# A change to a kernel

A Trainium2 kernel in raw Bass. Each change is traced through the code before it is run; then its result is given, and at the end why.

## The inputs

From the reference program:

~~~python
kernel_name = 'mk_vit_tower_d1_tok_img2048_r4_af148f'
~~~

The reference program's inputs, by name, type and shape:

~~~text
x: float32 [8, 256, 64, 2]
L0_tok_log_dt: float32 [256]
L0_tok_log_w_real: float32 [256, 64]
L0_tok_w_imag: float32 [256, 64]
L0_attn_w_q: float32 [512, 2048]
L0_attn_w_k: float32 [512, 512]
L0_attn_w_v: float32 [512, 512]
L0_attn_w_o: float32 [2048, 512]
L0_ffn_select_weight: float32 [8, 512, 8]
L0_ffn_select_mean_diff: float32 [8, 512]
L0_ffn_imp_center: float32 [8]
L0_ffn_imp_slope: float32 [8]
L0_ffn_lora_update: float32 [8, 512, 8]
L0_ffn_lora_degen: float32 [8, 512, 8]
L0_ffn_bias_w: float32 [8, 512]
L0_ffn_debias_w: float32 [8, 512]
~~~

## The kernel

This version passes the check below. Parts that the changes do not touch are left out, as marked.

~~~python
from contextlib import ExitStack
import numpy as np
import concourse.bass as bass
from concourse import mybir
F32 = mybir.dt.float32
F32R = mybir.dt.float32r
I32 = mybir.dt.int32
ALU = mybir.AluOpType
ACT = mybir.ActivationFunctionType
AX = mybir.AxisListType
P = 128
NB = 8
S = 256
D = 512
NS = 64
NH, NKV, HD = 16, 4, 128
NG = NKV
# ... lines 18 to 24 stand in the diff
LE = 8
TYPES = 3
NQ = 16
QH8 = P // NQ
HALF_Q = NQ // 2
# ... lines 30 to 33 left out
ROUND = 1.5 * 2.0 ** 23
# ... lines 35 to 52 left out
NCK = KC + QH
# ... lines 54 to 61 left out
RUNS = [
    [(1, 2), (2, 5), (5, 6), (6, 7), (7, 8)],
    [(0, 1), (1, 6), (6, 7), (7, 8)],
# ... lines 65 to 78 stand in the diff
    return g == 0 and at <= 4
def needs_ffn(g, at):
    return g == NG - 1 and at >= 2
def needs_norm2(g, at):
    return g == NG - 1 and at >= 1
# ... lines 84 to 89 stand in the diff
        def sem(name):
            return top.enter_context(nc.semaphore(name))
        def sb(name, shape, dt=F32, stack=top):
            return stack.enter_context(nc.sbuf_tensor(name, shape, dt))
        quad = top.enter_context(nc.psum_tensor("bank_quad", [P, 4, 512], F32))
        banks = [quad[:, k, :] for k in range(4)]
        pair = top.enter_context(nc.psum_tensor("bank_pair", [P, 2, 512], F32))
        banks += [pair[:, k, :] for k in range(2)]
        banks += [top.enter_context(nc.psum_tensor(f"bank{k}", [P, 512], F32)) for k in range(6, 8)]
# ... lines 99 to 103 left out
        wk = sb("w_hi", [P, KC, WC], F32R)
        wl = sb("w_lo", [P, KC, WC], F32R)
        raw = sb("raw", [P, 2, WC])
        cst = sb("cst", [P, C_ALL])
        cosT = cst[:, C_COS:C_COS + S]
        sinT = cst[:, C_SIN:C_SIN + S]
# ... lines 110 to 119 stand in the diff
        mixer = ExitStack()
        vtab = sb("vtab", [P, NQ, 2, 64], F32, mixer)
        vrot = sb("vrot", [P, NQ, 2, 64], F32, mixer)
# ... lines 123 to 137 left out
        bt = [sb(f"bt{k}", [P, 2, QH8, 64], F32, mixer) for k in range(2)]
        g1 = [sb(f"g1{k}", [P, 2, QH8, 64], F32, mixer) for k in range(2)]
# ... lines 140 to 145 stand in the diff
        small.close()
# ... lines 147 to 157 left out
        half = sb("half", [P, P], F32, scratch)
# ... lines 159 to 189 left out
        xt_h = sb("xt_hi", [P, NB, KC, S], F32R)
        xt_l = sb("xt_lo", [P, NB, KC, S], F32R)
        woh = sb("wo_hi", [P, QH, D], F32R)
        wol = sb("wo_lo", [P, QH, D], F32R)
        kq = sb("kq", [P, 1 + QH, S])
        kh = sb("kq_hi", [P, S + QH * P], F32R)
        kl = sb("kq_lo", [P, S + QH * P], F32R)
        sw = sb("swap", [P, 1 + QH, S])
# ... lines 198 to 204 stand in the diff
        otl = sb("ot_lo", [P, QH, S], F32R)
        norm_mem = sb("norm_mem", [P, 2 * TT * D])
        xn = norm_mem[:, 0:TT * D].rearrange("p (t d) -> p t d", t=TT)
        xnt = norm_mem[:, TT * D:2 * TT * D].rearrange("p (k s) -> p k s", k=KC)
        stats = sb("stats", [P, TT, 6])
# ... lines 210 to 216 stand in the diff
        def norm_set(m):
            return norm_sets[m - (2 * NB - 4)] if isinstance(m, int) and m > 2 * NB - 4 else norm_sets[0]
        pw = vtab[:].rearrange("p q r e -> p (q r e)")[:, 0:KC * FC].rearrange("p (k f) -> p k f", k=KC)
        left = [banks[6 + k][:, 0:4 * 64] for k in range(2)]
        left_c = [banks[6 + k][:, 4 * 64:5 * 64] for k in range(2)]
        def raw_slot(n):
            if n < NCK:
# ... lines 224 to 230 stand in the diff
            return raw[:, k, 0:width] if k < 2 else norm_mem[:, (k - 2) * WC:(k - 2) * WC + width]
        def dve_splits(n):
            return n >= NCK and n % NCK == KC - 1
        def wait_split(engine, n):
            by_dve = sum(dve_splits(m) for m in range(n + 1))
            engine.wait_ge(w_lo, n + 1 - by_dve)
            if by_dve:
                engine.wait_ge(w_lo_dve, by_dve)
        def raw_turn(n):
            return sum(raw_slot(m) == raw_slot(n) for m in range(n + 1))
        cst_in, par_in, mix_in, gate_in = sem("cst_in"), sem("par_in"), sem("mix_in"), sem("gate_in")
        raw_in = [sem(f"raw_in{k}") for k in range(6)]
# ... lines 243 to 248 left out
        left_ready, t2_done = sem("left_ready"), sem("t2_done")
        b_ready, edges, g1_ready, g2_ready, mixed, evac, xd_out = (
            sem("b_ready"), sem("b_edges"), sem("g1_ready"), sem("g2_ready"), sem("mixed_ready"), sem("evacuated"),
            [sem("xd_out0"), sem("xd_out1")])
        x_first, x_second, x_third, x_rest = sem("x_first"), sem("x_second"), sem("x_third"), sem("x_rest")
        pw_done, cw_mm, cw_done = sem("pw_done"), sem("cw_mm"), sem("cw_done")
        ln_st, ln_var, ln_pool, ln_rstd, xn_ready = (
            sem("ln_stats"), sem("ln_var"), sem("ln_pool"), sem("ln_rstd"), sem("xn_ready"))
        xt_ready, xt_hi, xt_lo = sem("xt_ready"), sem("xt_hi_done"), sem("xt_lo_done")
        proj, swapped, kq_cos, rot_sin, kq_rot, kq_hi, kq_lo = (
            sem("proj_ready"), sem("swapped"), sem("kq_cos"), sem("rot_sin"), sem("kq_rotated"), sem("kq_hi_done"),
            sem("kq_lo_done"))
# ... lines 261 to 267 stand in the diff
            sem("f_ready"), sem("f_read"), sem("gate_chain"), sem("gate_exp"), sem("m_ready"))
        xn_scaled, xn_added, x7_added = sem("xn_scaled"), sem("xn_added"), sem("last_xn_added")
# ... lines 270 to 275 stand in the diff
            engine.wait_ge(signal, value)
# ... lines 277 to 281 left out
        def _(sp):
            sp.dma_start(lg[:, 0, :], log_dt.rearrange("(hh h) -> hh h", hh=2).unsqueeze(1).to_broadcast(
                [2, NS, P])).then_inc(par_in, 16)
            sp.dma_start(wim[:], w_im).then_inc(wim_in, 16)
            sp.dma_start(cst[:], consts).then_inc(cst_in, 16)
            def load_raw(n):
                g, k = divmod(n, NCK)
                before = [m for m in range(n) if raw_slot(m) == raw_slot(n)]
                if before:
# ... lines 291 to 297 stand in the diff
            for hh in range(2):
                rows, cols = slice(hh * NS, (hh + 1) * NS), slice(hh * P, (hh + 1) * P)
                sp.dma_start(cre[rows].rearrange("p q e -> p (q e)"),
                             mix_c[0:NS, cols, :].rearrange("p h c -> p (h c)")).then_inc(mix_in, 16)
# ... lines 302 to 309 stand in the diff
            rows = x_dram.rearrange("(hh q m t) c (a j) -> q hh (t c a) m j", hh=2, q=NQ, t=2, j=64)
            with sp.Fori(0, NQ // 2) as it:
                for s in range(2):
                    sp.wait_ge(evac, it * 2 + (s + 1))
                    for hh in range(2):
                        sp.dma_start(rows[it * 2 + s, hh], st[s][:, hh, :, :]).then_inc(xd_out[s], 16)
            for s in range(2):
                sp.wait_ge(xd_out[s], 16 * 2 * (NQ // 2))
            tokens_in = x_dram.rearrange("(t p) c d -> p t c d", t=TT)
            sp.dma_start(x[:, :, 0, :], tokens_in[:, :, 0, :]).then_inc(x_first, 16)
            sp.dma_start(x[:, :, 1, :], tokens_in[:, :, 1, :]).then_inc(x_second, 16)
            sp.dma_start(x[:, :, 2, :], tokens_in[:, :, 2, :]).then_inc(x_third, 16)
            load_raw(KC)
# ... lines 323 to 330 stand in the diff
                    sp.dma_start(out[bb, t * P:(t + 1) * P, :], x[:, t, bb, :]).then_inc(stored, 16)
            for k, bb in enumerate((NB - 1, NB - 2)):
                for t in range(TT):
                    sp.wait_ge(out_ready, 2 * (NB - 2 + k) + t + 1)
                    sp.dma_start(out[bb, t * P:(t + 1) * P, :], x[:, t, bb, :]).then_inc(stored, 16)
            sp.wait_ge(stored, 16 * NB * TT)
        @block.gpsimd
        def _(pool):
            def split_lo(n):
# ... lines 340 to 346 stand in the diff
            def chunk(q, s):
# ... lines 348 to 377 left out
            second = slice(HALF_Q, NQ)
# ... lines 379 to 405 left out
            def rotate_sin(s, j):
                view, table, _, _ = rope_view(j)
# ... lines 408 to 442 left out
            def step(g, b, at):
# ... lines 444 to 485 left out
        def _(act):
# ... lines 487 to 493 stand in the diff
                split_hi(n)
# ... lines 495 to 575 left out
            nc.scalar.activation(cw[:], banks[7][:, 0:FC], ACT.Copy).then_inc(cw_done, 1)
            nc.scalar.activation(rinv[:, 0:1], cst[:, 0:1], ACT.Exp)
            def xt1(b):
                for q in range(2):
                    act.wait_ge(xt_ready, b * 2 + (q + 1))
                    nc.scalar.activation(xt_h[:, b, 2 * q:2 * q + 2, :].rearrange("p k s -> p (k s)"),
                                         banks[5 + q][:], ACT.Copy).then_inc(xt_hi, 1)
            def xt2(bb, first_bank=5):
                for q in range(2):
# ... lines 585 to 603 stand in the diff
                    act.wait_ge(kq_rot, s * 3 + (j + 1))
# ... lines 605 to 613 stand in the diff
            round_kq(0, (0,))
            split_hi(KC)
# ... lines 616 to 623 stand in the diff
                z = (mem or norm_set(NB + bb))["z"]
                nc.scalar.activation(z, z, ACT.Exp, scale=-1.0).then_inc(e_ready, 1)
            def mt_evac(bb):
                act.wait_ge(mt_ready, bb + 1)
                nc.scalar.activation(mt[:], banks[7][0:MC, 0:S], ACT.Copy).then_inc(mt_done, 1)
# ... lines 629 to 636 left out
            def round_probs(i):
# ... lines 638 to 652 stand in the diff
                    xt2(b - 2, 3)
                swap(i + 1, (1, 2))
# ... lines 655 to 658 left out
                if g < NG - 1 and at == NB - 2:
                    act.wait_ge(proj, (8 * (g + 1)) * 3)
                    for k in range(KC):
                        split_hi((g + 1) * NCK + k)
                if at == 0:
# ... lines 664 to 671 stand in the diff
            swap(1, (1,))
# ... lines 673 to 683 stand in the diff
            last = NG * NB - 1
# ... lines 685 to 691 stand in the diff
                for t in range(TT):
                    nc.scalar.activation(mem["xn"][:, t, :], mem["xn"][:, t, :], ACT.Copy,
# ... lines 694 to 696 left out
            for t in range(TT):
                act.wait_ge(xt_ready, 2 * (2 * NB - 1) + t + 1)
                nc.scalar.activation(xnt[:, :, t * P:(t + 1) * P], banks[3 + t][:].rearrange("p (k s) -> p k s", k=KC),
                                     ACT.Copy).then_inc(xt_hi, 1)
# ... lines 701 to 708 left out
        def _(dve):
# ... lines 710 to 740 left out
            def reduce_angles(k, src):
                step = ROUND / LE ** k
# ... lines 743 to 823 left out
            for lo, hi in ((1, TURN_AT), (TURN_AT, NQ // 2)):
# ... lines 825 to 830 left out
                with dve.Fori(lo, hi) as it:
                    for s in range(2):
                        dve.wait_ge(mixed, it * 2 + (s - 1))
# ... lines 834 to 844 stand in the diff
                v.tensor_tensor(row[:, 64:72], mean, mean, ALU.mult)
                v.tensor_tensor(row[:, 72:FC].rearrange("p (n h) -> p n h", n=NE), upd,
                                dbs[:, k, :].unsqueeze(2).to_broadcast([P, NE, HE]), ALU.mult).then_inc(pw_done, 1)
            dve.wait_ge(x_first, 16)
            def norm_stat(src, t):
                v.bn_stats(stats[:, t, :], src(t)).then_inc(ln_st, 1)
# ... lines 851 to 874 left out
            def xt_rest(b):
                for q in range(2):
                    dve.wait_ge(xt_hi, b * 2 + (q + 1))
# ... lines 878 to 886 stand in the diff
                view, _, _, _ = rope_view(j)
# ... lines 888 to 897 stand in the diff
# ... lines 898 to 900 left out
            def kq_rest(s, j):
                _, _, part, flat = rope_view(j)
                dve.wait_ge(kq_hi, s * 3 + (j + 1))
                v.tensor_tensor(flat(kl), part(kq), flat(kh).bitcast(F32), ALU.subtract).then_inc(kq_lo, 1)
# ... lines 905 to 953 left out
            def gates(bb, mem=None, tiles=TT):
# ... lines 955 to 957 left out
                one_minus, best, first = mem["one_minus"], mem["best"], mem["first"]
# ... lines 959 to 970 left out
                v.tensor_tensor(mm[:, :, 0:64].rearrange("p t (n h) -> p t n h", n=NE),
                                mem["gm"].rearrange("p t (n h) -> p t n h", n=NE),
                                onehot.unsqueeze(3).to_broadcast([P, tiles, NE, HE]), ALU.mult).then_inc(m_ready, 1)
                assert n[0] == GATE, n
            def finish(bb, in_banks=(5, 6), tiles=range(TT)):
                mem = norm_set(NB + bb)
                last_batch = isinstance(bb, int) and bb == NB - 1
                for t in tiles:
# ... lines 979 to 982 left out
# ... lines 983 to 995 stand in the diff
                        n = 2 * j + t
                        last = v.tensor_tensor_reduce(out=sm[:, j, cols], in0=banks[3 + j][:, cols], in1=m,
                                                      scale=-SCALE, scalar=3.0e38, op0=ALU.add, op1=ALU.min,
                                                      accum_out=mx[:, n:n + 1])
# ... lines 1000 to 1007 stand in the diff
                    v.reciprocal(rinv[:, 4 * k:4 * k + 4], rsum[:, 4 * k:4 * k + 4]).then_inc(r_ready, 1)
            def probs_rest(i):
                for j in range(3):
                    dve.wait_ge(pt_hi, i * 3 + (j + 1))
                    v.tensor_tensor(ptl[:, j, :], banks[5 + j][:], pth[:, j, :].bitcast(F32),
# ... lines 1013 to 1025 stand in the diff
                    xt_rest(b + 2)
                rope(i + 1, 1)
# ... lines 1028 to 1039 left out
                add_output(i - 1, (b - 1) if at else NB - 1, (0,))
# ... lines 1041 to 1056 stand in the diff
            rope(1, 1)
# ... lines 1058 to 1065 left out
            norm_apply(tokens(3), 3)
# ... lines 1067 to 1077 stand in the diff
            add_output(last - 1, NB - 2, (1,), 0)
            probs_rest(last)
            dve.wait_ge(x_added, 2 * last)
# ... lines 1081 to 1089 stand in the diff
            norm_stat(tokens(NB - 1), 0)
# ... lines 1091 to 1112 left out
        def _(pe):
            mmul = nc.tensor.matmul
            def split_product(dst, parts, start=True, stop=True):
                n = len(parts)
                for k, (lh, ll, rh, rl) in enumerate(parts):
                    mmul(dst, lh, rh, start=start and k == 0, stop=False, skip_group_check=True)
                    mmul(dst, ll, rh, start=False, stop=False, skip_group_check=True)
                    last = mmul(dst, lh, rl, start=False, stop=stop and k == n - 1, skip_group_check=True)
                return last
            def chunk(s):
                for m in range(QH8 // 2):
                    for k, (g, r) in enumerate(((g1, 0), (g1, 1), (g2, 0), (g2, 1))):
                        for t in range(2):
                            for hh in range(2):
                                rows = slice(hh * NS, (hh + 1) * NS)
# ... lines 1128 to 1162 left out
            def transpose_tokens(m, first_bank=5):
                normed = norm_set(m)["xn"]
                for q in range(2):
                    for k in range(2):
                        for t in range(TT):
                            col = (2 * q + k) * P
# ... lines 1169 to 1201 stand in the diff
                                start=k == 0, stop=k == KC - 1)
                return last
            def gate_product(bb, bank=0):
                gate_tile(0, bank)
                gate_tile(1, bank).then_inc(f_ready, 1)
# ... lines 1207 to 1219 left out
            def out_heads(t, bank, heads):
                parts = [(oth[:, h, t * P:(t + 1) * P], otl[:, h, t * P:(t + 1) * P], woh[:, h, :], wol[:, h, :])
                         for h in heads]
                return split_product(banks[bank][:], parts, start=heads[0] == 0, stop=heads[-1] == QH - 1)
            def out_product(i):
                for t in range(TT):
                    out_heads(t, 3 + t, range(QH)).then_inc(o_ready, 1)
# ... lines 1227 to 1232 left out
            first_tokens(0)
# ... lines 1234 to 1249 stand in the diff
                    if j == 0 and not (first or no_output):
# ... lines 1251 to 1255 left out
                    bank = banks[3 + j]
                    mmul(bank[:, 0:P], kq[:, 1 + j, 0:P], kq[:, 0, 0:P], start=True, stop=True, skip_group_check=True)
                    qs = slice(S + j * P, S + (j + 1) * P)
                    split_product(bank[:, P:3 * P], [(kh[:, qs], kl[:, qs], kh[:, 0:S], kl[:, 0:S])]).then_inc(s_ready, 1)
            def transpose_probs(i):
                for j in range(2):
                    pe.wait_ge(p_norm, i * 4 + (2 * j + 2))
                    for h in range(2):
                        for t in range(2):
                            last = nc.tensor.transpose(banks[5 + j][:, h * S + t * P:h * S + (t + 1) * P],
                                                       sm[:, 2 * j + h, t * P:(t + 1) * P], ident)
                    last.then_inc(tr_ready, 1)
# ... lines 1268 to 1279 stand in the diff
                                  start=False).then_inc(pv_ready, 1)
# ... lines 1281 to 1287 stand in the diff
                        transpose_tokens(b + 2)
                    if needs_finish(g, at):
                        pe.wait_ge(s_masked, i * 4 + 4)
                        update_product(b - 3)
                    if needs_ffn(g, at):
                        pe.wait_ge(xn_ready, b + (NB - 1))
                        pe.wait_ge(s_masked, i * 4 + 2)
# ... lines 1295 to 1300 stand in the diff
                        gate_product(b - 2)
                if g == 0 and at < NB - 1:
# ... lines 1303 to 1310 stand in the diff
                    pe.wait_ge(xt_lo, b * 2 + 6)
                transpose_probs(i)
                pe.wait_ge(s_masked, i * 4 + 4)
                pe.wait_ge(ot_lo, i * 2)
# ... lines 1315 to 1321 stand in the diff
                    pe.wait_ge(f_read, b - 1)
                attend(i)
                if needs_ffn(g, at):
                    update_rows(b - 2)
# ... lines 1326 to 1345 stand in the diff
            out_heads(0, 0, (0, 1))
# ... lines 1347 to 1356 left out
            pe.wait_ge(v_lo, last + 1)
# ... lines 1358 to 1364 stand in the diff
            out_heads(0, 3, (2, 3)).then_inc(o_ready, 1)
            out_heads(1, 4, range(QH)).then_inc(o_ready, 1)
# ... lines 1367 to 1397 left out
def kernel(x, L0_tok_log_dt, L0_tok_log_w_real, L0_tok_w_imag, L0_attn_w_q, L0_attn_w_k, L0_attn_w_v, L0_attn_w_o,
# ... lines 1399 to 1405 left out
    wq = a(L0_attn_w_q).reshape(KC, P, NG, QH * HD).transpose(2, 0, 1, 3)
    wk = a(L0_attn_w_k).reshape(KC, P, NG, HD).transpose(2, 0, 1, 3)
    wv = a(L0_attn_w_v).reshape(KC, P, NG, HD).transpose(2, 0, 1, 3)
    def chunks(w):
        return w.reshape(KC, P, -1).transpose(1, 0, 2)
    arrays = {
        "mix_c": by_row.reshape(P, S, NB),
        "mix_s": by_row[::-1].reshape(P, S, NB),
# ... lines 1414 to 1420 stand in the diff
                                  chunks(a(L0_ffn_lora_update).transpose(1, 0, 2))], axis=-1),
# ... lines 1422 to 1437 left out
~~~

## The check

Each version is built for the chip and then run in the instruction-level simulator with its race detector on. The run must end, and the outputs must be finite and agree with the reference within bounds. A version can fail by a data race, a semaphore race, a deadlock, NaN or inf, wrong values, a read of memory that it has not written, or a refusal by the build. The simulator fills memory that was never written with NaN and refuses most reads of bytes that still belong to an earlier tile.

## Change 1, to the kernel above

~~~diff
--- before.py
+++ after.py
@@ -18,7 +18,7 @@
 QH = NH // NKV
 KC = D // P
 TT = S // P
-WC = HD + HD + QH * HD
+WC = HD + 2 * HD + QH * HD
 NE, SE, HE = 8, 8, 8
 FC = NE * SE + NE + NE * HE
 MC = NE * HE + NE
@@ -65,14 +65,20 @@
     [(0, 1), (1, 6), (6, 7), (7, 8)],
     [(0, 1), (1, 2), (2, 3), (3, 7)],
 ]
-def steps(engine, body):
+def steps(engine, body, unrolled=()):
     for g in range(NG):
-        for lo, hi in RUNS[g]:
+        for lo, hi in [(b, b + 1) for b in range(RUNS[g][0][0], NB)] if g in unrolled else RUNS[g]:
             if hi - lo == 1:
                 body(g, lo, lo)
             else:
                 with engine.Fori(lo, hi) as b:
                     body(g, b, lo)
+def w_width(g):
+    return WC if g % 2 == 0 else WC - 2 * HD
+def key_bank(g, b):
+    return 7 if g % 2 == 0 or (isinstance(b, int) and b == 0) else 0
+def step_after(g, b, at):
+    return (g, b + 1) if at < NB - 1 else (g + 1, 0)
 def needs_xt(g, at):
     return g == 0 and at <= 5
 def needs_norm1(g, at):
@@ -84,6 +90,7 @@
 def needs_finish(g, at):
     return g == NG - 1 and at >= 3
 def tower(nc, mix_c, mix_s, log_dt, log_wr, w_im, w_qkv, w_o, w_gate, w_gmul, w_upd, centers, slopes, consts, out):
+    v_dram = nc.dram_tensor("later_v", [NB, P, S], F32, kind="Internal").ap()
     x_dram = nc.dram_tensor("mixed", [S, NB, D], F32, kind="Internal").ap()
     top = ExitStack()
     with top:
@@ -110,10 +117,10 @@
         mask = cst[:, C_MASK:C_MASK + 2 * P]
         ident = cst[:, C_ID:C_ID + P]
         ones = cst[:, C_ONES:C_ONES + P]
-        fw = sb("fw", [P, KC, FC])
-        dw = sb("dw", [MC, D])
+        fw = raw[:, 0, 0:KC * FC].rearrange("p (k f) -> p k f", k=KC)
+        mt = raw[0:MC, 0, KC * FC:KC * FC + S]
+        dw = raw[0:MC, 1, 0:D]
         cw = sb("cw", [P, FC])
-        dbs = sb("dbs", [P, KC, NE])
         spare = sb("spare", [1, 9])
         ctr = sb("ctr", [P, NE])
         slp = sb("slp", [P, NE])
@@ -140,6 +147,8 @@
         g2 = [sb(f"g2{k}", [P, 2, QH8, 64], F32, mixer) for k in range(2)]
         st = [sb(f"st{k}", [P, 2, QH8 // 2, 64], F32, mixer) for k in range(2)]
         raw_more = sb("raw_more", [P, 2, WC], F32, mixer)
+        fw_mix = sb("fw_mix", [P, KC, FC], F32, mixer)
+        dbs = sb("dbs", [P, KC, NE], F32, mixer)
         small = ExitStack()
         ang = sb("ang", [P, TYPES, P, LE], F32, small)
         rnd = sb("rnd", [P, TYPES, P, LE], F32, small)
@@ -198,7 +207,7 @@
         sm = sb("sm", [P, QH, 3 * P])
         pth = sb("pt_hi", [P, 3, 512], F32R)
         ptl = sb("pt_lo", [P, 3, 512], F32R)
-        vt = sb("vt", [P, S])
+        v_next = sb("v_next", [P, TT, HD])
         vh = sb("v_hi", [P, TT, HD], F32R)
         vl = sb("v_lo", [P, TT, HD], F32R)
         oth = sb("ot_hi", [P, QH, S], F32R)
@@ -210,7 +219,6 @@
         mx = sb("mx", [P, 2 * QH])
         rsum = sb("rsum", [P, 2 * QH])
         rinv = sb("rinv", [P, 2 * QH])
-        mt = sb("mt", [MC, S])
         norm_sets = [carve(sb("norm_set", [P, SET])[:])] + late_sets
         norm_sets[0]["xn"] = xn
         late_fifth["mv"], late_fifth["rstd"] = norm_sets[0]["mv"], norm_sets[0]["rstd"]
@@ -224,7 +232,7 @@
                 return n % 2 + (4 if 2 <= n < KC else 0)
             return (n - NCK) % 4
         def raw_chunk(n):
-            width = WC if n % NCK < KC else D
+            width = w_width(n // NCK) if n % NCK < KC else D
             k = raw_slot(n)
             if k >= 4:
                 return raw_more[:, k - 4, 0:width]
@@ -261,7 +269,8 @@
         s_ready, s_masked, p_exp, r_ready, p_norm = (
             sem("scores_ready"), sem("scores_masked"), sem("p_exp"), sem("rinv_ready"), sem("p_norm"))
         tr_ready, pt_hi, pt_lo = sem("tr_ready"), sem("pt_hi_done"), sem("pt_lo_done")
-        vt_ready, v_hi, v_lo = sem("vt_ready"), sem("v_hi_done"), sem("v_lo_done")
+        v_ready, v_hi, v_lo = sem("v_ready"), sem("v_hi_done"), sem("v_lo_done")
+        v_next_done, v_stored, v_loaded, ffn_in = sem("v_next_done"), sem("v_stored"), sem("v_loaded"), sem("ffn_in")
         pv_ready, ot_hi, ot_lo = sem("pv_ready"), sem("ot_hi_done"), sem("ot_lo_done")
         o_ready, x_added = sem("o_ready"), sem("x_added")
         f_ready, f_read, gate, e_ready, m_ready = (
@@ -270,6 +279,8 @@
         mt_ready, mt_done, d_ready, out_ready, stored = (
             sem("mt_ready"), sem("mt_done"), sem("d_ready"), sem("out_ready"), sem("stored"))
         block = top.enter_context(nc.Block())
+        def v_of(half):
+            return banks[0].rearrange("p (t c) -> p t c", t=TT)[:, :, half * HD:(half + 1) * HD]
         def d_turn(bb):
             return 2 * NB - 3 - bb if isinstance(bb, int) and bb >= NB - 2 else bb
         def wait_apart(engine, signal, value, slot):
@@ -291,7 +302,7 @@
                     wait_split(sp, before[-1])
                 elif n >= NCK:
                     sp.wait_ge(xt_ready, 2 * NB)
-                src = w_qkv[g, k] if k < KC else w_o[g, k - KC]
+                src = w_qkv[g, k, :, 0:w_width(g)] if k < KC else w_o[g, k - KC]
                 sp.dma_start(raw_chunk(n), src).then_inc(raw_in[raw_slot(n)], 16)
             for n in range(KC):
                 load_raw(n)
@@ -302,8 +313,7 @@
                 for r in range(2):
                     sp.dma_start(cim[rows, :, r, :],
                                  mix_s[0:NS, cols, :].rearrange("p (q h) c -> p q (h c)", q=NQ)).then_inc(mix_in, 16)
-            sp.dma_start(fw[:], w_gate).then_inc(gate_in, 16)
-            sp.dma_start(dw[:], w_upd).then_inc(gate_in, 16)
+            sp.dma_start(fw_mix[:], w_gate).then_inc(gate_in, 16)
             sp.dma_start(dbs[:], w_gmul).then_inc(gate_in, 16)
             sp.dma_start(ctr[:], centers.unsqueeze(0).to_broadcast([P, NE])).then_inc(gate_in, 16)
             sp.dma_start(slp[:], slopes.unsqueeze(0).to_broadcast([P, NE])).then_inc(gate_in, 16)
@@ -323,8 +333,42 @@
             load_raw(KC + 1)
             for t in range(TT):
                 sp.dma_start(x[:, t, 3:NB, :], tokens_in[:, t, 3:NB, :]).then_inc(x_rest, 16)
-            for n in range(KC + 2, NCK * NG):
-                load_raw(n)
+            later = v_next[:].rearrange("p t d -> p (t d)")
+            def store_v(g, b):
+                sp.wait_ge(v_next_done, (g // 2) * NB + b + 1)
+                sp.dma_start(v_dram[b], later).then_inc(v_stored, 16)
+            def load_v(g, b):
+                sp.wait_ge(v_stored, 16 * (g // 2 + 1) * NB)
+                if b:
+                    sp.wait_ge(v_lo, g * NB + b)
+                sp.dma_start(later, v_dram[b]).then_inc(v_loaded, 16)
+            def load_ffn():
+                wait_split(sp, NCK * NG - QH)
+                sp.dma_start(fw[:], w_gate).then_inc(ffn_in, 16)
+                wait_split(sp, NCK * NG - QH + 1)
+                sp.dma_start(dw[:], w_upd).then_inc(ffn_in, 16)
+            store_v(0, 0)
+            for g in range(NG):
+                for n in range(g * NCK + KC + (0 if g else 2), (g + 1) * NCK):
+                    load_raw(n)
+                if g % 2 == 0:
+                    for b in range(0 if g else 1, 2):
+                        store_v(g, b)
+                else:
+                    load_v(g, 1)
+                    load_v(g, 2)
+                if g < NG - 1:
+                    for n in range((g + 1) * NCK, (g + 1) * NCK + KC):
+                        load_raw(n)
+                else:
+                    load_ffn()
+                if g % 2 == 0:
+                    for b in range(2, NB):
+                        store_v(g, b)
+                    load_v(g + 1, 0)
+                else:
+                    for b in range(3, NB):
+                        load_v(g, b)
             with sp.Fori(0, NB - 2) as bb:
                 for t in range(TT):
                     sp.wait_ge(out_ready, bb * 2 + (t + 1))
@@ -340,7 +384,7 @@
                 k = n % NCK
                 pool.wait_ge(w_hi, n + 1)
                 if k < KC:
-                    hi, lo = wk[:, k, :], wl[:, k, :]
+                    hi, lo = wk[:, k, 0:w_width(n // NCK)], wl[:, k, 0:w_width(n // NCK)]
                 else:
                     hi, lo = woh[:, k - KC, :], wol[:, k - KC, :]
                 nc.gpsimd.tensor_tensor(lo, raw_chunk(n), hi.bitcast(F32), ALU.subtract).then_inc(w_lo, 1)
@@ -487,7 +531,7 @@
             def split_hi(n):
                 k = n % NCK
                 act.wait_ge(raw_in[raw_slot(n)], 16 * raw_turn(n))
-                dst = wk[:, k, :] if k < KC else woh[:, k - KC, :]
+                dst = wk[:, k, 0:w_width(n // NCK)] if k < KC else woh[:, k - KC, :]
                 nc.scalar.activation(dst, raw_chunk(n), ACT.Copy).then_inc(w_hi, 1)
             nc.scalar.dma_start(lg[:, 1, :], log_wr).then_inc(par_in, 16)
             for n in range(2):
@@ -585,19 +629,15 @@
                     act.wait_ge(xt_ready, bb * 2 + (2 * NB + q + 1))
                     nc.scalar.activation(xnt[:, 2 * q:2 * q + 2, :].rearrange("p k s -> p (k s)"),
                                          banks[first_bank + q][:], ACT.Copy).then_inc(xt_hi, 1)
-            def swap(s, parts=range(3)):
+            def swap(s, parts=range(3), keys=7):
                 for j in parts:
                     view, _, _, _ = rope_view(j)
                     act.wait_ge(proj, s * 3 + (j + 1))
                     if j == 0 and (not isinstance(s, int) or s):
                         act.wait_ge(kq_rot, s * 3)
-                        act.wait_ge(vt_ready, s)
-                    src = banks[j][:, 0:S] if j == 0 else banks[j][:].rearrange("p (h s) -> p h s", h=2)
+                    src = banks[keys][:, 0:S] if j == 0 else banks[j][:].rearrange("p (h s) -> p h s", h=2)
                     nc.scalar.activation(view(sw)[0:64], src[64:128], ACT.Copy)
-                    last = nc.scalar.activation(view(sw)[64:128], src[0:64], ACT.Copy)
-                    if j == 0:
-                        last = nc.scalar.activation(vt[:], banks[0][:, S:2 * S], ACT.Copy)
-                    last.then_inc(swapped, 1)
+                    nc.scalar.activation(view(sw)[64:128], src[0:64], ACT.Copy).then_inc(swapped, 1)
             def round_kq(s, parts=range(3)):
                 for j in parts:
                     _, _, part, flat = rope_view(j)
@@ -605,9 +645,21 @@
                     if j == 0 and (not isinstance(s, int) or s):
                         act.wait_ge(s_ready, s * 4)
                     nc.scalar.activation(flat(kh), part(kq), ACT.Copy).then_inc(kq_hi, 1)
-            def round_v(s, bank=2):
-                act.wait_ge(vt_ready, s + 1)
-                nc.scalar.activation(vh[:].rearrange("p t d -> p (t d)"), banks[bank][:, 0:S], ACT.Copy).then_inc(v_hi, 1)
+            def round_v(g, b):
+                if g % 2 == 0:
+                    act.wait_ge(v_ready, b + ((g // 2) * NB + 1))
+                    nc.scalar.activation(vh[:], v_of(0), ACT.Copy).then_inc(v_hi, 1)
+                else:
+                    act.wait_ge(v_loaded, b * 16 + 16 * ((g // 2) * NB + 1))
+                    nc.scalar.activation(vh[:], v_next[:], ACT.Copy).then_inc(v_hi, 1)
+            def keep_next_v(g, b):
+                if g % 2 == 0:
+                    act.wait_ge(v_ready, b + ((g // 2) * NB + 1))
+                    if g or not isinstance(b, int) or b:
+                        act.wait_ge(v_stored, b * 16 + 16 * (g // 2) * NB)
+                    if g and isinstance(b, int) and b == 0:
+                        act.wait_ge(v_lo, g * NB)
+                    nc.scalar.activation(v_next[:], v_of(1), ACT.Copy).then_inc(v_next_done, 1)
             xt1(0)
             swap(0, range(2))
             xt1(1)
@@ -616,8 +668,9 @@
             swap(0, (2,))
             round_kq(0, (1,))
             split_hi(KC + 1)
-            round_v(0, 7)
             round_kq(0, (2,))
+            round_v(0, 0)
+            keep_next_v(0, 0)
             swap(1, (0,))
             def gate_exp(bb, mem=None):
                 act.wait_ge(gate, bb * GATE + GATE_Z)
@@ -638,15 +691,16 @@
                 for j in range(3):
                     act.wait_ge(tr_ready, i * 3 + (j + 1))
                     nc.scalar.activation(pth[:, j, :], banks[5 + j][:], ACT.Copy).then_inc(pt_hi, 1)
-            def round_attn(i):
+            def round_attn(i, first_bank=1):
                 for j in range(2):
                     act.wait_ge(pv_ready, i * 2 + (j + 1))
                     nc.scalar.activation(oth[:, 2 * j:2 * j + 2, :].rearrange("p h s -> p (h s)"),
-                                         banks[j][:], ACT.Copy).then_inc(ot_hi, 1)
+                                         banks[first_bank + j][:], ACT.Copy).then_inc(ot_hi, 1)
             def step(g, b, at):
                 i = b + 8 * g
+                after = step_after(g, b, at)
                 exponents(i)
-                swap(i + 1, (0,))
+                swap(i + 1, (0,), key_bank(*after))
                 if needs_xt(g, at):
                     xt1(b + 2)
                 if needs_ffn(g, at):
@@ -664,8 +718,9 @@
                     act.wait_ge(o_ready, 8 * g * 2)
                     for k in range(KC, NCK):
                         split_hi(g * NCK + k)
+                keep_next_v(*after)
                 round_attn(i)
-                round_v(i + 1)
+                round_v(*after)
                 if needs_ffn(g, at):
                     mt_evac(b - 2)
             exponents(0)
@@ -673,11 +728,12 @@
             xt1(2)
             round_kq(1, (0,))
             round_probs(0)
+            swap(1, (2,))
             round_kq(1, (1,))
-            swap(1, (2,))
             round_kq(1, (2,))
+            keep_next_v(0, 1)
             round_attn(0)
-            round_v(1)
+            round_v(0, 1)
             for k in range(KC + 2, NCK):
                 split_hi(k)
             steps(act, step)
@@ -685,7 +741,7 @@
             exponents(last)
             xt2(NB - 3, 3)
             round_probs(last)
-            round_attn(last)
+            round_attn(last, 0)
             def scale_normed(bb):
                 mem = norm_set(NB + bb)
                 act.wait_ge(gate, bb * GATE + GATE_KEEP)
@@ -834,11 +890,11 @@
                         grid_b(s, it * 2 + s, it * 2 + s)
                         grid_g(s, it * 2 + s)
                         sum_b(s, it * 2 + s)
-            dve.wait_ge(gate_in, 80)
+            dve.wait_ge(gate_in, 64)
             for k in range(KC):
-                sel = fw[:, k, 0:NE * SE].rearrange("p (n s) -> p n s", n=NE)
-                mean = fw[:, k, NE * SE:NE * SE + NE]
-                upd = fw[:, k, NE * SE + NE:FC].rearrange("p (n h) -> p n h", n=NE)
+                sel = fw_mix[:, k, 0:NE * SE].rearrange("p (n s) -> p n s", n=NE)
+                mean = fw_mix[:, k, NE * SE:NE * SE + NE]
+                upd = fw_mix[:, k, NE * SE + NE:FC].rearrange("p (n h) -> p n h", n=NE)
                 row = pw[:, k, 0:FC]
                 v.tensor_tensor(row[:, 0:64].rearrange("p (n s) -> p n s", n=NE), sel,
                                 mean.unsqueeze(2).to_broadcast([P, NE, SE]), ALU.mult)
@@ -878,9 +934,9 @@
                     v.tensor_tensor(xt_l[:, b, 2 * q:2 * q + 2, :].rearrange("p k s -> p (k s)"), banks[5 + q][:],
                                     xt_h[:, b, 2 * q:2 * q + 2, :].rearrange("p k s -> p (k s)").bitcast(F32),
                                     ALU.subtract).then_inc(xt_lo, 1)
-            def rope(s, j):
+            def rope(s, j, keys=7):
                 view, table, _, _ = rope_view(j)
-                src = banks[j][:, 0:S] if j == 0 else banks[j][:].rearrange("p (h s) -> p h s", h=2)
+                src = banks[keys][:, 0:S] if j == 0 else banks[j][:].rearrange("p (h s) -> p h s", h=2)
                 dve.wait_ge(swapped, s * 3 + (j + 1))
                 v.tensor_tensor(view(kq), src, table(cosT), ALU.mult).then_inc(kq_cos, 1)
             def rope_add(s, j):
@@ -888,10 +944,10 @@
                 dve.wait_ge(rot_sin, s * 3 + (j + 1))
                 dve.wait_ge(kq_cos, s * 3 + (j + 1))
                 v.tensor_tensor(view(kq), view(kq), view(sw), ALU.add).then_inc(kq_rot, 1)
-            def v_rest(s, bank=2):
+            def v_rest(g, s):
                 dve.wait_ge(v_hi, s + 1)
-                v.tensor_tensor(vl[:].rearrange("p t d -> p (t d)"), banks[bank][:, 0:S],
-                                vh[:].rearrange("p t d -> p (t d)").bitcast(F32), ALU.subtract).then_inc(v_lo, 1)
+                v.tensor_tensor(vl[:], v_of(0) if g % 2 == 0 else v_next[:], vh[:].bitcast(F32),
+                                ALU.subtract).then_inc(v_lo, 1)
             norm_stats(tokens(0), 0)
             norm_apply(tokens(0), 0)
             xt_rest(0)
@@ -983,13 +1039,13 @@
                     dve.wait_ge(d_ready, d_turn(bb) * 2 + (t + 1))
                     v.scalar_tensor_tensor(x[:, t, bb, :], banks[in_banks[t]][:], mem["best"][:, t:t + 1],
                                            x[:, t, bb, :], ALU.mult, ALU.add).then_inc(out_ready, 1)
-            def attn_rest(i, j):
+            def attn_rest(i, j, first_bank=1):
                 dve.wait_ge(ot_hi, i * 2 + (j + 1))
                 hs = slice(2 * j, 2 * j + 2)
-                v.tensor_tensor(otl[:, hs, :].rearrange("p h s -> p (h s)"), banks[j][:],
+                v.tensor_tensor(otl[:, hs, :].rearrange("p h s -> p (h s)"), banks[first_bank + j][:],
                                 oth[:, hs, :].rearrange("p h s -> p (h s)").bitcast(F32),
                                 ALU.subtract).then_inc(ot_lo, 1)
-            def masked_scores(i, first=False, with_v=True):
+            def masked_scores(i, first=False, v_group=None):
                 for j in range(QH):
                     wait_apart(dve, s_ready, i * 4 + (j + 1), j)
                     for t, cols, m in ((0, slice(0, P), mask[:, P:2 * P]), (1, slice(P, 3 * P), mask)):
@@ -1000,8 +1056,8 @@
                     last.then_inc(s_masked, 1)
                     if j == 1 and not first:
                         attn_rest(i - 1, 1)
-                if with_v:
-                    v_rest(i)
+                if v_group is not None:
+                    v_rest(v_group, i)
             def reciprocals(i, halves=range(2)):
                 for k in halves:
                     dve.wait_ge(p_exp, i * 4 + (2 * k + 2))
@@ -1013,13 +1069,13 @@
                                     ALU.subtract).then_inc(pt_lo, 1)
             def step(g, b, at):
                 i = b + 8 * g
-                masked_scores(i)
+                masked_scores(i, v_group=g)
                 if needs_norm1(g, at):
                     norm_stats(tokens(b + 3), b + 3)
                 if needs_ffn(g, at):
                     norm_apply(tokens(b - 2), b + (NB - 2), second=True)
                 reciprocals(i)
-                rope(i + 1, 0)
+                rope(i + 1, 0, key_bank(*step_after(g, b, at)))
                 if needs_finish(g, at):
                     finish(b - 3)
                 if needs_xt(g, at):
@@ -1041,16 +1097,17 @@
                 if g < NG - 1 and at == NB - 2:
                     n = (g + 1) * NCK + KC - 1
                     dve.wait_ge(w_hi, n + 1)
-                    v.tensor_tensor(wl[:, KC - 1, :], raw_chunk(n), wk[:, KC - 1, :].bitcast(F32),
+                    cols = slice(0, w_width(g + 1))
+                    v.tensor_tensor(wl[:, KC - 1, cols], raw_chunk(n), wk[:, KC - 1, cols].bitcast(F32),
                                     ALU.subtract).then_inc(w_lo_dve, 1)
                 add_output(i - 1, (b - 1) if at else NB - 1, (1,))
                 if needs_norm2(g, at):
                     wait_apart(dve, x_added, i * 2, 5)
                     norm_stats(tokens(b - 1), b + (NB - 1))
                 attn_rest(i, 0)
-            masked_scores(0, True, False)
+            masked_scores(0, True)
             reciprocals(0, (0,))
-            v_rest(0, 7)
+            v_rest(0, 0)
             norm_apply(tokens(2), 2)
             reciprocals(0, (1,))
             rope(1, 0)
@@ -1067,11 +1124,11 @@
             attn_rest(0, 0)
             steps(dve, step)
             last = NG * NB - 1
-            masked_scores(last, with_v=False)
+            masked_scores(last)
             reciprocals(last, (0,))
             norm_apply(tokens(NB - 3), 2 * NB - 3, second=True)
             reciprocals(last, (1,))
-            v_rest(last)
+            v_rest(NG - 1, last)
             add_output(last - 1, NB - 2, (0,), 0)
             dve.wait_ge(x_added, 2 * last - 1)
             norm_stat(tokens(NB - 2), 0)
@@ -1081,9 +1138,9 @@
             norm_stat(tokens(NB - 2), 1)
             norm_collect(2 * NB - 2)
             gate_read(NB - 3, 2)
-            attn_rest(last, 0)
+            attn_rest(last, 0, 0)
             norm_apply(tokens(NB - 2), 2 * NB - 2, second=True)
-            attn_rest(last, 1)
+            attn_rest(last, 1, 0)
             gate_scores(NB - 3)
             add_output(last, NB - 1, (0,))
             dve.wait_ge(x_added, 2 * last + 1)
@@ -1169,33 +1226,37 @@
                             last = nc.tensor.transpose(banks[first_bank + q][:, k * S + t * P:k * S + (t + 1) * P],
                                                        normed[:, t, col:col + P], ident)
                     last.then_inc(xt_ready, 1)
-            def w_parts(b, c):
-                cols = slice(c * HD, (c + 1) * HD)
+            def w_parts(b, first):
+                cols = slice(first, first + HD)
                 return [(wk[:, k, cols], wl[:, k, cols], xt_h[:, b, k, :], xt_l[:, b, k, :]) for k in range(KC)]
-            def project_kv(b):
-                split_product(banks[0][:, 0:S], w_parts(b, 0))
-                split_product(banks[0][:, S:2 * S], w_parts(b, 1)).then_inc(proj, 1)
-            def project_q(b, j):
+            def project_k(g, b):
+                split_product(banks[key_bank(g, b)][:, 0:S], w_parts(b, 0)).then_inc(proj, 1)
+            def project_q(g, b, j):
                 for h in range(2):
-                    last = split_product(banks[1 + j][:, h * S:(h + 1) * S], w_parts(b, 2 + 2 * j + h))
+                    last = split_product(banks[1 + j][:, h * S:(h + 1) * S], w_parts(b, w_width(g) - (QH - 2 * j - h) * HD))
                 last.then_inc(proj, 1)
-            def project(s, b, after_kv, before_last):
+            def project_v(g, b):
+                cols = slice(HD, 3 * HD)
+                for t in range(TT):
+                    rows = slice(t * P, (t + 1) * P)
+                    last = split_product(banks[0][:, t * 2 * HD:(t + 1) * 2 * HD],
+                                         [(xt_h[:, b, k, rows], xt_l[:, b, k, rows], wk[:, k, cols], wl[:, k, cols])
+                                          for k in range(KC)])
+                last.then_inc(v_ready, 1)
+            def project(s, g, b, after_k, before_last):
+                if g % 2:
+                    pe.wait_ge(v_next_done, (g // 2 + 1) * NB)
+                project_k(g, b)
+                after_k()
                 pe.wait_ge(ot_lo, s * 2 - 3)
-                project_kv(b)
-                after_kv()
+                project_q(g, b, 0)
                 pe.wait_ge(ot_lo, s * 2 - 2)
-                project_q(b, 0)
-                pe.wait_ge(v_lo, s)
                 before_last()
-                project_q(b, 1)
-            def turn_v(bank):
-                for t in range(TT):
-                    last = nc.tensor.transpose(banks[bank][:, t * P:(t + 1) * P], vt[:, t * P:(t + 1) * P], ident)
-                last.then_inc(vt_ready, 1)
-            def transpose_v(s):
-                pe.wait_ge(swapped, s * 3 + 3)
-                pe.wait_ge(kq_cos, s * 3 + 3)
-                turn_v(2)
+                project_q(g, b, 1)
+                if g % 2 == 0:
+                    pe.wait_ge(v_lo, s)
+                    pe.wait_ge(v_next_done, b + (g // 2) * NB)
+                    project_v(g, b)
             def gate_tile(t, bank):
                 for k in range(KC):
                     last = mmul(banks[bank][:, t * S:t * S + FC], xnt[:, k, t * P:(t + 1) * P], fw[:, k, :],
@@ -1234,16 +1295,16 @@
             keep_warm(1)
             wait_split(pe, KC - 1)
             pe.wait_ge(xt_lo, 2)
-            project_kv(0)
-            project_q(0, 0)
+            pe.wait_ge(cw_done, 1)
+            project_k(0, 0)
+            project_q(0, 0, 0)
             first_tokens(1)
-            pe.wait_ge(swapped, 1)
-            turn_v(7)
-            project_q(0, 1)
+            project_q(0, 0, 1)
+            project_v(0, 0)
             pe.wait_ge(xt_lo, 4)
             pe.wait_ge(swapped, 1)
             pe.wait_ge(kq_cos, 1)
-            project_kv(1)
+            project_k(0, 1)
             def scores(i, first=False, no_output=False):
                 pe.wait_ge(kq_lo, i * 3 + 2)
                 for j in range(QH):
@@ -1268,12 +1329,12 @@
                 for h in range(QH):
                     last = nc.tensor.transpose(banks[7][:, h * P:(h + 1) * P], sm[:, h, 2 * P:3 * P], ident)
                 last.then_inc(tr_ready, 1)
-            def attend(i):
+            def attend(i, first_bank=1):
                 pe.wait_ge(pt_lo, i * 3 + 3)
                 pe.wait_ge(v_lo, i + 1)
                 for j in range(2):
-                    split_product(banks[j][:], [(vh[:, 0, :], vl[:, 0, :], pth[:, j, :], ptl[:, j, :])], stop=False)
-                    second = banks[j][:].rearrange("p (h s) -> p h s", h=2)[:, :, P:S]
+                    split_product(banks[first_bank + j][:], [(vh[:, 0, :], vl[:, 0, :], pth[:, j, :], ptl[:, j, :])], stop=False)
+                    second = banks[first_bank + j][:].rearrange("p (h s) -> p h s", h=2)[:, :, P:S]
                     cols = slice(j * S, (j + 1) * S)
                     split_product(second, [(vh[:, 1, :], vl[:, 1, :], pth[:, 2, cols].rearrange("p (h s) -> p h s", h=2),
                                             ptl[:, 2, cols].rearrange("p (h s) -> p h s", h=2))],
@@ -1281,7 +1342,7 @@
             def step(g, b, at):
                 i = b + 8 * g
                 scores(i, no_output=g == 0 and at == 1)
-                def after_kv():
+                def after_k():
                     if needs_xt(g, at):
                         pe.wait_ge(xn_ready, b + 3)
                         pe.wait_ge(s_masked, i * 4 + 4)
@@ -1295,6 +1356,8 @@
                         transpose_tokens(b + (NB - 2), 3)
                 def before_last():
                     if needs_ffn(g, at):
+                        if at == 2:
+                            pe.wait_ge(ffn_in, 32)
                         pe.wait_ge(xt_hi, b * 2 + (2 * NB - 2))
                         pe.wait_ge(swapped, i * 3 + 4)
                         pe.wait_ge(kq_cos, i * 3 + 4)
@@ -1303,8 +1366,10 @@
                     pe.wait_ge(xt_lo, b * 2 + 4)
                 if at == NB - 1:
                     wait_split(pe, (g + 1) * NCK + KC - 1)
-                project(i + 1, (b + 1) if at < NB - 1 else 0, after_kv, before_last)
+                project(i + 1, *step_after(g, b, at), after_k, before_last)
                 pe.wait_ge(pt_lo, i * 3)
+                pe.wait_ge(swapped, i * 3 + 4)
+                pe.wait_ge(kq_cos, i * 3 + 4)
                 if needs_finish(g, at):
                     pe.wait_ge(out_ready, b * 2 - 4)
                 if needs_xt(g, at):
@@ -1315,7 +1380,6 @@
                 if at == 1:
                     wait_split(pe, g * NCK + NCK - 1)
                 out_product(i - 1)
-                transpose_v(i + 1)
                 pe.wait_ge(swapped, i * 3 + 6)
                 pe.wait_ge(kq_cos, i * 3 + 6)
                 if needs_ffn(g, at):
@@ -1326,20 +1390,23 @@
             scores(0, first=True)
             pe.wait_ge(kq_cos, 2)
             pe.wait_ge(swapped, 2)
-            project_q(1, 0)
+            project_q(0, 1, 0)
             pe.wait_ge(xn_ready, 3)
             pe.wait_ge(s_masked, 4)
             transpose_tokens(2)
-            project_q(1, 1)
+            project_q(0, 1, 1)
+            pe.wait_ge(v_lo, 1)
+            pe.wait_ge(v_next_done, 1)
+            project_v(0, 1)
             pe.wait_ge(xt_lo, 6)
-            pe.wait_ge(v_lo, 1)
+            pe.wait_ge(swapped, 4)
+            pe.wait_ge(kq_cos, 4)
             transpose_probs(0)
             keep_warm(1, 3)
-            pe.wait_ge(swapped, 5)
-            pe.wait_ge(kq_cos, 5)
+            pe.wait_ge(swapped, 6)
+            pe.wait_ge(kq_cos, 6)
             attend(0)
-            transpose_v(1)
-            steps(pe, step)
+            steps(pe, step, unrolled=(0, 2))
             last = NG * NB - 1
             scores(last)
             pe.wait_ge(ot_lo, last * 2 - 1)
@@ -1358,7 +1425,7 @@
             pe.wait_ge(xt_hi, 2 * (2 * NB - 2))
             gate_product(NB - 3, 2)
             pe.wait_ge(x_added, 2 * last)
-            attend(last)
+            attend(last, 0)
             pe.wait_ge(ot_lo, 2 * last + 1)
             out_heads(0, 3, (0, 1))
             pe.wait_ge(ot_lo, 2 * last + 2)
@@ -1414,7 +1481,9 @@
         "log_dt": a(L0_tok_log_dt),
         "log_wr": a(L0_tok_log_w_real).reshape(2, P, NS).transpose(0, 2, 1).reshape(P, P),
         "w_im": a(L0_tok_w_imag).reshape(2, P, NS).transpose(0, 2, 1).reshape(P, P),
-        "w_qkv": np.concatenate([wk, wv, wq], axis=-1),
+        "w_qkv": np.stack([np.concatenate([wk[g], wv[g], wv[g + 1], wq[g]] if g % 2 == 0 else
+                                          [wk[g], wq[g], np.zeros_like(wv[g]), np.zeros_like(wv[g])], axis=-1)
+                           for g in range(NG)]),
         "w_o": a(L0_attn_w_o).reshape(NG, QH, HD, D),
         "w_gate": np.concatenate([chunks(a(L0_ffn_select_weight).transpose(1, 0, 2)),
                                   chunks(a(L0_ffn_select_mean_diff).T),
~~~

### Trace

1. Hunks in order.
- `WC` grows from 768 to 896; `steps` gains `unrolled`; new `w_width`, `key_bank`, `step_after`; new DRAM `v_dram` [8,128,256].
- `fw`, `mt`, `dw` become views of `raw`; `fw_mix`, `dbs` move to `mixer`; `vt` becomes `v_next`.
- `raw_chunk`, `load_raw`, `split_hi`, `split_lo` use `w_width`.
- Semaphores `v_ready`, `v_next_done`, `v_stored`, `v_loaded`, `ffn_in`; `v_of` views bank 0.
- SP: `store_v`, `load_v`, `load_ffn` among the raw loads; `gate_in` has four DMAs.
- ACT: `swap` reads `banks[keys]`; `round_v`, `keep_next_v`; `round_attn` on banks 1, 2.
- DVE: `gate_in` 64; `rope`, `v_rest`, `attn_rest` follow.
- PE: `project_k/q/v`, `transpose_v` removed, `attend` on banks 1, 2, groups 0 and 2 unrolled.
- Host: new `w_qkv` layout.

2. Shapes and space. Even groups hold k, v, v-next, q in 896 columns; `w_width(g) - (QH - 2*j - h)*HD` starts q at 384. Odd groups have width 640 and q starts at 128, as the host packs it. `FC` = 136, `MC` = 72: `fw` takes columns 0..544 of `raw[:,0]`, `mt` 544..800, both under 896. `wk` and `wl` grow 2 KiB each, `raw` 1 KiB; `fw` (2176 B), `dw` (2048 B), `dbs` (128 B) and `mt` (1024 B) leave. Net after the mixer: 5120 − 5376, a small decrease. `raw_slot` 2 and 3 end at 1792 of 2048 in `norm_mem`. `gate_in`: 4 × 16 = 64.

3. Does `load_ffn` overwrite live chunks? NCK = 8. Slots for n ≥ 8 are (n−8)%4: slot 0 last holds 28, slot 1 holds 29. `wait_split(sp, 28)` and `wait_split(sp, 29)` precede the two DMAs. PE waits `ffn_in` 32 at `at == 2`; RUNS[3] has (2,3) as a single trip, ahead of the first `gate_product` and of every use of `dw` and `mt`.

4. `v_next`, even groups. `keep_next_v(g,b)` waits `v_stored` ≥ 16b + 128(g//2), the store of b−1; `store_v` waits `v_next_done`. One store is in flight at a time. At (2,0) `v_lo` ≥ 16 covers `v_rest` of s = 15, the last reader of loaded data. `store_v(2,0)` rewrites `v_dram[0]` long after its load was waited on through `v_loaded`, `v_hi`, `v_lo`.

5. `v_next`, odd groups. `load_v(1,0)` waits `v_stored` 128; `load_v(1,b)` waits `v_lo` ≥ 8+b, that is `v_rest(8+b−1)`, which follows `v_hi`. `round_v(1,b)` waits 16(b+1); `round_v(3,0)` waits 144, the ninth load. Loads are serial, so each wait has one meaning.

6. SP order against deadlock. In g = 0, chunks 6, 7 reuse slots 0, 1 after chunks 4, 5, split early. Chunks 8..11 wait on 6, 7 (split at the end of ACT's prologue) and `xt_ready` 16 (PE step at = 5). `store_v(0,2)` is issued only afterwards. ACT's step (0,2) runs `keep_next_v(0,3)`, which waits `v_stored` ≥ 48, that is `store_v(0,2)`. That is suspect; step 7 follows it.

7. Chunk by chunk. `raw_slot(n)` for n < 8 is `n % 2 + (4 if 2 <= n < KC else 0)`: slots 0,1,4,5,0,1,0,1. For n = 8, 9 slots 0, 1 have earlier users, so `if before: wait_split(sp, before[-1])` applies with 6 and 7. For n = 10 the slot is 2, `before` is empty and n ≥ NCK, so `sp.wait_ge(xt_ready, 2 * NB)` needs 16. SP's sequence is `store_v(0,0)`, loads 6, 7, `store_v(0,1)`, loads 8, 9, then the wait for `xt_ready` ≥ 16. At that point `v_stored` can reach 32 and no more.

8. When does `xt_ready` reach 16? `transpose_tokens` adds 2 per batch. `xt1(b)` waits 2b+1, 2b+2, so batch 7 brings 16. The prologue covers batches 0, 1, 2 (value 6). `after_k` in step (0,b) runs `transpose_tokens(b + 2)` for `at <= 5`, so batch 7 comes in PE step b = 5, inside `project(6, 0, 6, ...)`.

9. What must PE pass before step 5? Each step's `project(i+1, 0, b+1)` ends with `pe.wait_ge(v_next_done, b + (g // 2) * NB)` on the projected batch.
- Step 1: batch 2 needs `v_next_done` 2, given by `keep_next_v(0,0)` and `(0,1)`. `xt_ready` is 8.
- Step 2: batch 3 needs 3. `keep_next_v(0,2)` in ACT step 1 waits `v_stored` 32, which `store_v(0,1)` supplies. `xt_ready` is 10.
- Step 3: `after_k` would bring 12 at most; batch 4 needs `v_next_done` 4, from `keep_next_v(0,3)` in ACT step 2, waiting `v_stored` ≥ 3·16 = 48.
ACT stops earlier than PE: `round_attn(2)` stands behind that wait, so `ot_hi` for i = 2 never comes, and PE's `ot_lo` wait `s*2−3` = 5 in step 3 already holds it.

10. The cycle. SP waits `xt_ready` 16; PE raises it only in step 5; PE cannot leave step 3 without ACT's step 2; ACT waits `v_stored` 48; only `store_v(0,2)` gives it, and it stands in `for b in range(2, NB)` after `for n in range((g + 1) * NCK, (g + 1) * NCK + KC): load_raw(n)`. The printed lines of `load_raw` are complete, and `raw_slot` is printed across the kernel and hunk context: `if n < NCK:` then `return (n - NCK) % 4`. No m < 10 maps to slot 2: values are 0,1,4,5,0,1,0,1,0,1. The wait is taken. No other line increments `v_stored`. The cycle holds on every schedule.

11. Does a fault come before it? Bank 7 in the prologue: `project_k(0,0)` waits `cw_done`; `project_k(0,1)` waits `swapped` 1 and `kq_cos` 1; `transpose_probs(0)` waits `swapped` 4 and `kq_cos` 4. Bank 0: `project_v(0,0)` increments `v_ready` after both halves. ACT then reads it in `round_v(0,0)` and `keep_next_v(0,0)`, and DVE's `v_rest(0,0)` waits only `v_hi` 1. So DVE's read of `v_of(0)` can overlap ACT's read of `v_of(1)`, with nothing ordering them in the prologue. The Trainium skill, "PSUM — Partial Sum Buffer", counts two engines reading one bank and quadrant together as a collision. DVE arrives there after `masked_scores(0)` and `reciprocals(0, (0,))`, which waits `p_exp` 2 from `exponents(0)`, issued on ACT after `keep_next_v(0,0)`. The same page calls ScalarE's queue strict FIFO and has engine-attached increments fire on completion, so that chain closes the overlap. In later steps `keep_next_v` precedes `round_v`, and `v_hi` covers both.

12. Bank 7 in steps: `project_k` for i+1 follows `scores(i)`; the earlier reader `probs_rest(i−1)` is covered by `attend(i−1)` waiting `pt_lo`. `attend` on banks 1, 2 follows `swapped` and `kq_cos` i·3+6. `project_q` waits `ot_lo` 2s−3 and 2s−2 for banks 1 and 2. `vh` is rewritten after `round_attn` waits `pv_ready`. `keep_warm` and `first_tokens` are left out.

13. Build. `key_bank` with a register `b` returns 0 for odd groups; group 0 on DVE and ACT gets 7 by parity. `project_v` uses F32R operands with 256 output columns, within a bank. `load_v` is a plain copy of one dtype. No refusal follows from the printed lines.

14. Weighing. The early PSUM accesses are ordered by the waits quoted, and the build shows no certain fault. The cycle of step 10 through `xt_ready` 16 and `v_stored` 48 is certain in group 0, before any group 1 to 3 code runs. The forecast is a deadlock.

Verdict before the run: it deadlocks (chance of passing: 4 in 100).

### Result

The version deadlocked.

~~~text
DeadlockException: Deadlock detected!
simulate(): machine quiescent with 45 timeline(s) still parked — deadlock:
  core 0 I-128: parked on SemWait { wait: SyncWait { sync_type: semaphore, id: 153, ant_name: Some("xt_ready"), wait_mode: sem_ge_imm, wait_value: Some(16), wait_reg: None }, receive_overhead_ns: 0 }
  core 0 I-1660: parked on SemWait { wait: SyncWait { sync_type: semaphore, id: 175, ant_name: Some("v_stored"), wait_mode: sem_ge_reg, wait_value: None, wait_reg: Some("Activation_tmp_1657") }, receive_overhead_ns: 8 }
  core 0 I-3231: parked on SemWait { wait: SyncWait { sync_type: semaphore, id: 179, ant_name: Some("ot_hi_done"), wait_mode: sem_ge_reg, wait_value: None, wait_reg: Some("DVE_tmp_3228") }, receive_overhead_ns: 7 }
  core 0 I-5540: parked on SemWait { wait: SyncWait { sync_type: semaphore, id: 164, ant_name: Some("scores_masked"), wait_mode: sem_ge_imm, wait_value: Some(16), wait_reg: None }, receive_overhead_ns: 29 }
[cut]
~~~

## Trying a fix

Step 10 found it: `xt_ready` 16 is SP's wait, and ACT's register-valued `v_stored` wait matches its 48. DVE's `ot_hi` follows from ACT; PE's `s_masked` 16 is step 3. The message is cut. Stores 2 to 5 must precede chunks 8 to 11; store 7 must follow.

~~~diff
--- before.py
+++ after.py
@@ -353,5 +353,5 @@
                     load_raw(n)
                 if g % 2 == 0:
-                    for b in range(0 if g else 1, 2):
+                    for b in range(0 if g else 1, NB - 2):
                         store_v(g, b)
                 else:
@@ -364,5 +364,5 @@
                     load_ffn()
                 if g % 2 == 0:
-                    for b in range(2, NB):
+                    for b in range(NB - 2, NB):
                         store_v(g, b)
                     load_v(g + 1, 0)
~~~

Stores 0 to 5 need ACT only through step 4, so PE reaches step 5 and `xt_ready` 16. Chunks 8 to 11 are then loaded before ACT's step 6 splits them, ahead of `keep_next_v(0, 7)`. Group 2 has the same order, with chunks 24 to 27. Counts and space stay unchanged. The risk is a race in groups 1 to 3, which the deadlock hid, or in left-out lines; a pass is likelier. Chance of passing: 77 in 100.

The patched version passed the check.

The run confirms that the new SP order ends the cycle; the patched version was not run on a chip. The patch cures the fault.

"Stores 2 to 5 must precede chunks 8 to 11" is too strong: stores 2 to 4 ahead of chunk 10 suffice. Chunks 8 and 9 give up their earlier issue. Group 2's chunks do not wait on `xt_ready`, so its reordering is not proven necessary.

## Why change 1 failed

The rule comes from the code: a blocking wait in SP's stream holds every DMA behind it, whether or not that DMA needs the wait. `load_raw` hides such a wait for the first user of a slot in `norm_mem`. Before the change the same wait stood there, but no compute engine needed anything queued behind it before PE's step 5.

On a chip the waits are equally unsatisfiable, which the Trainium skill, "Debugging Trainium Hangs", lists as a cause of hangs (not run).

The trace in hindsight. Steps 7 to 10 decided it. Step 9 misplaces PE's stop: "PE's `ot_lo` wait `s*2−3` = 5 in step 3 already holds it". The message shows PE parked earlier, on `scores_masked`, so that wait is not reached: `project` calls `after_k()` ahead of `pe.wait_ge(ot_lo, s * 2 - 3)`, and `after_k` waits for `s_masked`.

Step 11's bank 0 suspicion was closed in the trace, and those lines stand unchanged in the patched version. Step 12 left `keep_warm` and `first_tokens` unseen.

To carry over. When new DMAs that compute engines wait on are interleaved into an issuing engine's stream, list every blocking wait ahead of each one, including those hidden in helpers such as `load_raw`, and check that its producer can get there without the DMA queued behind it.
